# Second token half's projection overlapped with the last attention unit: PSUM bank map, LayerNorm statistics, xn2 order and last expert weight load rearranged

A Trainium2 kernel in raw Bass, reviewed for correctness before it was run.

## The reference

~~~python
import numpy as np
import jax
import jax.numpy as jnp
def _softmax(x, axis=-1):
    return jax.nn.softmax(x, axis=axis)
def _gelu(x):
    return jax.nn.gelu(x, approximate=True)
def _silu(x):
    return jax.nn.silu(x)
def _sigmoid(x):
    return jax.nn.sigmoid(x)
def _layernorm(x, axis=-1, eps=1e-05):
    m = jnp.mean(x, axis=axis, keepdims=True)
    v = jnp.var(x, axis=axis, keepdims=True)
    return (x - m) / jnp.sqrt(v + eps)
def _scatter_add(tgt, idx, src, axis=0):
    return tgt.at[idx].add(src)
def _segment_sum(src, seg, n):
    return jax.ops.segment_sum(src, seg, n)
kernel_name = 'mk_seq_preln_d1_jaxref_r8_412ad1'
def setup_inputs(seed: int=0):
    np.random.seed(seed)
    _w = jnp.asarray
    def _L0_attn_setup():
        import jax, jax.numpy as jnp
        import numpy as np
        HIDDEN = 256
        N_HEADS = 16
        HEAD_DIM = HIDDEN // N_HEADS
        def rotate_half(x):
            x1, x2 = jnp.split(x, 2, axis=-1)
            return jnp.concatenate([-x2, x1], axis=-1)
        key = jax.random.key(seed)
        k0, k1, k2, k3, k4 = jax.random.split(key, 5)
        B, S = (1, 256)
        scale = 1.0 / np.sqrt(HIDDEN)
        return {'hidden_states': jax.random.normal(k0, (B, S, HIDDEN), dtype=jnp.float32), 'Wq': jax.random.normal(k1, (HIDDEN, HIDDEN), dtype=jnp.float32) * scale, 'Wk': jax.random.normal(k2, (HIDDEN, HIDDEN), dtype=jnp.float32) * scale, 'Wv': jax.random.normal(k3, (HIDDEN, HIDDEN), dtype=jnp.float32) * scale, 'Wo': jax.random.normal(k4, (HIDDEN, HIDDEN), dtype=jnp.float32) * scale, 'gate': jnp.zeros((1, N_HEADS, 1, 1), dtype=jnp.float32)}
    _L0_attn_in = _L0_attn_setup()
    def _L0_ffn_setup():
        import jax, jax.numpy as jnp
        import numpy as np
        B, S, H, F, E, K = (2, 128, 256, 688, 8, 2)
        key = jax.random.key(seed)
        k0, k1, k2, k3, k4 = jax.random.split(key, 5)
        x = jax.random.normal(k0, (B, S, H), dtype=jnp.float32)
        router_w = jax.random.normal(k1, (E, H), dtype=jnp.float32) * 0.02
        gate_w = jax.random.normal(k2, (E, F, H), dtype=jnp.float32) * 0.02
        up_w = jax.random.normal(k3, (E, F, H), dtype=jnp.float32) * 0.02
        down_w = jax.random.normal(k4, (E, H, F), dtype=jnp.float32) * 0.02
        return {'x': x, 'router_w': router_w, 'gate_w': gate_w, 'up_w': up_w, 'down_w': down_w}
    _L0_ffn_in = _L0_ffn_setup()
    _d = {'L0_attn_hidden_states': _L0_attn_in['hidden_states'], 'L0_attn_Wq': _L0_attn_in['Wq'], 'L0_attn_Wk': _L0_attn_in['Wk'], 'L0_attn_Wv': _L0_attn_in['Wv'], 'L0_attn_Wo': _L0_attn_in['Wo'], 'L0_attn_gate': _L0_attn_in['gate'], 'L0_ffn_router_w': _L0_ffn_in['router_w'], 'L0_ffn_gate_w': _L0_ffn_in['gate_w'], 'L0_ffn_up_w': _L0_ffn_in['up_w'], 'L0_ffn_down_w': _L0_ffn_in['down_w']}
    _x0 = _d['L0_attn_hidden_states']
    _d['L0_attn_hidden_states'] = jax.random.normal(jax.random.fold_in(jax.random.key(seed), 1), (1, 1024, 256), dtype=_x0.dtype)
    del _x0
    return _d
def reference(L0_attn_hidden_states, L0_attn_Wq, L0_attn_Wk, L0_attn_Wv, L0_attn_Wo, L0_attn_gate, L0_ffn_router_w, L0_ffn_gate_w, L0_ffn_up_w, L0_ffn_down_w):
    def _L0_attn_ref(hidden_states, Wq, Wk, Wv, Wo, gate):
        import jax, jax.numpy as jnp
        import numpy as np
        HIDDEN = 256
        N_HEADS = 16
        HEAD_DIM = HIDDEN // N_HEADS
        def rotate_half(x):
            x1, x2 = jnp.split(x, 2, axis=-1)
            return jnp.concatenate([-x2, x1], axis=-1)
        B, S, H = hidden_states.shape
        q = hidden_states @ Wq.T
        k = hidden_states @ Wk.T
        v = hidden_states @ Wv.T
        inv_freq = 1.0 / 10000.0 ** (jnp.arange(0, H, 2, dtype=jnp.float32) / H)
        t = jnp.arange(S, dtype=jnp.float32)
        freqs = t[:, None] * inv_freq[None, :]
        emb = jnp.concatenate([freqs, freqs], axis=-1)[None]
        cos, sin = (jnp.cos(emb), jnp.sin(emb))
        q = q * cos + rotate_half(q) * sin
        k = k * cos + rotate_half(k) * sin
        def split_heads(x):
            return x.reshape(B, S, N_HEADS, HEAD_DIM).transpose(0, 2, 1, 3)
        q, k, v = (split_heads(q), split_heads(k), split_heads(v))
        k_feat = jax.nn.elu(k) + 1.0
        memory = jnp.einsum('bhsd,bhse->bhde', k_feat, v)
        norm_term = k_feat.sum(axis=2)
        q_feat = jax.nn.elu(q) + 1.0
        mem_out = jnp.einsum('bhsd,bhde->bhse', q_feat, memory)
        denom = jnp.einsum('bhsd,bhd->bhs', q_feat, norm_term)[..., None]
        mem_out = mem_out / denom
        scale = 1.0 / jnp.sqrt(jnp.float32(HEAD_DIM))
        scores = jnp.einsum('bhqd,bhkd->bhqk', q, k) * scale
        attn = jnp.einsum('bhqk,bhkd->bhqd', jax.nn.softmax(scores, axis=-1), v)
        g = jax.nn.sigmoid(gate)
        combined = g * mem_out + (1.0 - g) * attn
        combined = combined.transpose(0, 2, 1, 3).reshape(B, S, H)
        return combined @ Wo.T
    def _L0_ffn_ref(x, router_w, gate_w, up_w, down_w):
        import jax, jax.numpy as jnp
        import numpy as np
        B, S, H, F, E, K = (2, 128, 256, 688, 8, 2)
        b, s, h = x.shape
        xf = x.reshape(-1, h)
        logits = xf @ router_w.T
        top_v, top_i = jax.lax.top_k(logits, K)
        probs = jax.nn.softmax(top_v.astype(jnp.float32), axis=-1).astype(logits.dtype)
        combine = jnp.sum(jax.nn.one_hot(top_i, E, dtype=x.dtype) * probs[..., None], axis=1)
        g = jnp.einsum('th,efh->etf', xf, gate_w)
        u = jnp.einsum('th,efh->etf', xf, up_w)
        y = jnp.einsum('etf,ehf->eth', jax.nn.silu(g) * u, down_w)
        out = jnp.einsum('te,eth->th', combine, y)
        return out.reshape(b, s, h)
    x = L0_attn_hidden_states
    x = x + _L0_attn_ref(_layernorm(x, axis=-1), L0_attn_Wq, L0_attn_Wk, L0_attn_Wv, L0_attn_Wo, L0_attn_gate)
    x = x + _L0_ffn_ref(_layernorm(x, axis=-1), L0_ffn_router_w, L0_ffn_gate_w, L0_ffn_up_w, L0_ffn_down_w)
    return x
_drawn_inputs = setup_inputs
def setup_inputs(seed=0):
    import zlib
    import numpy as np
    out = dict(_drawn_inputs(seed))
    spreads = {'L0_attn_gate': (0.0, 0.8)}
    factors = {'L0_ffn_router_w': 3.276,
     'L0_ffn_gate_w': 2.879,
     'L0_ffn_up_w': 2.855,
     'L0_ffn_down_w': 2.86}
    for name, (base, spread) in spreads.items():
        noise = np.random.default_rng([zlib.crc32(name.encode()), seed]).standard_normal(out[name].shape)
        drawn = base * np.exp(spread * noise) if base else spread * noise
        out[name] = jnp.asarray(drawn.astype(out[name].dtype))
    for name, factor in factors.items():
        out[name] = (out[name] * factor).astype(out[name].dtype)
    return out
~~~

## The kernel before

This version passed the check below.

Parts that the change does not touch are left out, as marked.

~~~python
from contextlib import ExitStack
import concourse.bass as bass
from concourse import mybir
from concourse.alu_op_type import AluOpType as ALU
import numpy as np
ACT = mybir.ActivationFunctionType
F32, BF16, U32, I32 = mybir.dt.float32, mybir.dt.bfloat16, mybir.dt.uint32, mybir.dt.int32
AX = mybir.AxisListType
P = 128
T, H, NH = 1024, 256, 16
HD = H // NH
TT, HB = T // P, H // P
HALF = T // 2
E, F, K = 8, 688, 2
FB = [P, P, P, P, 88, 88]
FO = [sum(FB[:i]) for i in range(len(FB))]
FN = F // 2
NTILE = (K * T + E * (P - 1)) // P
PAIRS = (NTILE - 1) // 2
NSLOT = (E * T) + P
ROW = H + 2
EPS = 1e-5
NQ = NH // 4
UNITS = 2 * NQ
STEPS = 32
GROUPS = 6
QPART = [0, 0, 1, 1, 0, 2]
KPART = [0, 1, 0, 1, 2, 0]
SROWS = GROUPS * HD
LEAD = 44
PEEL = 11
C_ID, C_MASK, C_TRI, C_LTI, C_J, C_IOTA = 0, 128, 256, 384, 448, 512
C_EVEN = C_IOTA + E
C_ROW0 = C_EVEN + PAIRS
C_PAD = C_ROW0 + NTILE + 1
C_TOK = C_PAD + 1
C_LIST = C_TOK + TT
C_TAU = C_LIST + E
NCONST = C_TAU + (NTILE + 1) * E
def constants():
# ... lines 41 to 47 left out
    c[:, C_J:C_J + E * E] = np.tile(np.arange(T // P) * P, E)
# ... lines 49 to 58 left out
def block_kernel(nc, x_d, w_d, rope_d, const_d, gate_d, router_d, gu_d, dn_d, out_d):
    ctx = ExitStack()
    with ctx:
        WORDS = 53200
        mem = ctx.enter_context(nc.sbuf_tensor("mem", [P, WORDS], F32))
        psum = ctx.enter_context(nc.psum_tensor("psum", [P, 8, 512], F32))
# ... lines 65 to 74 left out
        G = 0
# ... lines 76 to 92 left out
        A = E * HB * 2 * F
# ... lines 94 to 176 left out
        parts_d = nc.dram_tensor("parts_d", [2, 3, H, T], BF16).ap()
        xg_d = nc.dram_tensor("xg_d", [NSLOT, ROW], F32).ap()
        sum_d = nc.dram_tensor("sum_d", [T + P, H], F32).ap()
        def sem(name):
            return ctx.enter_context(nc.semaphore(name))
# ... lines 182 to 206 left out
        combT_ps, combT_ready, wo_ps, x2_ready, xn2_ready, row_ready, xn2T_ps, xn2T_ready = (sem(n) for n in
            ("combT_ps", "combT_ready", "wo_ps", "x2_ready", "xn2_ready", "row_ready", "xn2T_ps", "xn2T_ready"))
        lg_ps, lg_read, top_ready, pexp_ready, chosen_ready, rank_ps, slot_ready, expert_ready = (sem(n) for n in
            ("lg_ps", "lg_read", "top_ready", "pexp_ready", "chosen_ready", "rank_ps", "slot_ready", "expert_ready"))
        sum_init, scattered = sem("sum_init"), sem("scattered")
        gu_in, dn_in = sem("gu_in"), sem("dn_in")
        xg_in = [sem("xg_in0"), sem("xg_in1")]
        xgT_ps, xgT_ready, gu_ps, silu_ready, hid_ready = (sem(n) for n in
# ... lines 215 to 218 left out
        QK_IDX = [(0, 0), (0, 1), (1, 0), (1, 1)]
# ... lines 220 to 224 left out
        ALL = STEPS * UNITS
        def attention(eng, steps):
            for t in range(PEEL):
                steps(0, t)
            with eng.Fori(0, NQ // 2) as i:
                for t in range(PEEL, 2 * STEPS + PEEL):
                    steps(i, t)
            for t in range(PEEL, NQ * STEPS):
                steps(NQ // 2, t)
        LW = P + 8
        LIN = [list(range(g, min(g + 3, HB * TT))) for g in range(0, HB * TT, 3)]
        LIN_BANK = [4, 5, 6, 7, 6, 7]
        def bank(hf, idx):
            return idx if hf else 7
        POST = {NQ * STEPS + n: w for n, w in {
            13: ("combT", 0), 14: ("copy", 0), 15: ("combT", 1), 16: ("copy", 1),
            18: ("wo", 0), 19: ("add", 0), 27: ("wo", 1), 28: ("add", 1), 31: ("norm", 0),
            STEPS + 12: ("xn2T", 2), STEPS + 13: ("copy", 2), STEPS + 14: ("xn2T", 3),
            STEPS + 15: ("copy", 3), STEPS + 17: ("logits", 0), STEPS + 18: ("choose", 0),
            STEPS + 20: ("top", 0), STEPS + 28: ("rank", 0), STEPS + 29: ("place", 0)}.items()}
        def place(i, t):
            return 2 * i + t // STEPS, t % STEPS, 2 * STEPS * i + t
        block = ctx.enter_context(nc.Block())
        @block.sync
        def _(sp):
            for i in range(4):
                sp.dma_start(x[:, 2 * i:2 * i + 2, :], x_v[:, 2 * i:2 * i + 2, :]).then_inc(x_in[i], 16)
                if i == 1:
                    sp.dma_start(const, const_d).then_inc(const_in, 16)
            sp.dma_start(wqkv[:, 1], w_d[:, 1]).then_inc(w_in[1], 16)
            sp.dma_start(wo, w_d[:, 3]).then_inc(wo_in, 16)
            sp.dma_start(router, router_d).then_inc(router_in, 16)
            def parts_out(i):
# ... lines 258 to 261 left out
            def k_stack(qd, done):
                for g in range(GROUPS):
                    src = parts_d[0, KPART[g]].rearrange("(q j r) t -> q r j t", j=4, r=HD)[qd]
                    sp.dma_start(kst[g * HD:(g + 1) * HD, qd], src).then_inc(done, 16)
            def q_stack(qd, hf, sl):
                for g in range(GROUPS):
                    src = parts_d[1, QPART[g]].rearrange("(q j r) t -> q r j t", j=4, r=HD)[qd]
                    sp.dma_start(qst[g * HD:(g + 1) * HD, sl], src[:, :, cols(hf)]).then_inc(q_in, 16)
            def max_rows(u, sl):
                sp.wait_ge(mT_ready, u + 1)
                for s in range(2):
                    dst = qst[SROWS + s:SROWS + s + 1, sl].rearrange("p j q -> p (j q)")
                    sp.dma_start(dst, mT[16 * s:16 * s + 16]).then_inc(mrow_in, 16)
            for i in range(3):
# ... lines 276 to 290 left out
            with sp.Fori(1, NQ + 1) as u:
                sp.wait_ge(exp_ready, STEPS * u)
                sp.wait_ge(q_in, 16 * GROUPS * (u + 3))
                q_stack(u - 1, 1, (u + 3) % 4)
# ... lines 295 to 301 left out
            sp.dma_start(sum_d[T:], x[:, 0]).then_inc(sum_init, 16)
            sp.wait_ge(scattered, 16 * K * TT)
            sp.wait_ge(expert_ready, 2)
            def load_xg(t, par):
# ... lines 306 to 321 left out
        def _(pool):
# ... lines 323 to 331 left out
            for i, (w, hf) in enumerate(QK_IDX):
                o, c = (kT, qT)[w], cols(hf)
                pool.wait_ge(rope_mul, i + 1)
                nc.gpsimd.tensor_tensor(o[:, 0, c], tmp[:, 0], tmp[:, 1], ALU.subtract)
                nc.gpsimd.tensor_tensor(o[:, 1, c], tmp[:, 2], tmp[:, 3], ALU.add).then_inc(rope_ready, 1)
            tv = tmp.rearrange("p (b h) c -> p b (h c)", b=HB)
            for i, dst in enumerate((kfeat, qfeat)):
                pool.wait_ge(relu_ready, i + 1)
                pool.wait_ge(nexp_ready, i + 1)
                if i == 1:
                    pool.wait_ge(v_ps, 4)
                nc.gpsimd.tensor_tensor(dst, relu, tv, ALU.add).then_inc(feat_ready, 1)
            def stage_v(u, sl, qd):
                c = qd % 2 * 4 * HD
# ... lines 346 to 350 left out
            pool.wait_ge(xg_set, 1)
            pool.wait_ge(lin_ps, len(LIN))
            for i in range(4):
                pool.wait_ge(part_out[i], 48)
            def fill(lo, hi):
                pool.dma_start(xg_d[lo:hi].rearrange("(n p) h -> p n h", p=P),
                               xn2[:, 0, 0:1].to_broadcast([P, (hi - lo) // P, ROW])).then_inc(xg_filled, 16)
            for e in range(E):
                for m in range(2):
                    pool.wait_ge(av_ps, 4 * (e - e % 2) + 2 * (e % 2) + m + 1)
                    if m == 0:
                        fill(e * T, (e + 1) * T)
                    elif e < E - 1:
                        pool.dma_start(gu[:, e], gu_d[:, e]).then_inc(gu_in, 16)
                    else:
                        fill(E * T, NSLOT)
                if e in (2, 4, 6):
                    u = e // 2 + 1
                    stage_v(u, u % 2, u % NQ)
            pool.wait_ge(av_ps, 8 * NQ)
            stage_v(NQ + 1, (NQ + 1) % 2, 1)
            def scatter(hf):
                pool.wait_ge(slot_ready, hf + 1)
# ... lines 374 to 378 left out
            reciprocal_root(slice(0, 4), 5)
            for u in (UNITS - 2, UNITS - 1):
                pool.wait_ge(av_ps, 8 * (u - 1))
                stage_v(u, u % 2, u % NQ)
            pool.wait_ge(xg_filled, 16 * (E + 1))
            scatter(0)
            pool.wait_ge(sct_ps, ALL)
            for c, (o, n) in enumerate(zip(FO, FB)):
                pool.dma_start(dn[0:n, c], dn_d[o:o + n]).then_inc(dn_in, 16)
            reciprocal_root(slice(4, 8), 6)
            scatter(1)
            pool.dma_start(gu[:, E - 1], gu_d[:, E - 1]).then_inc(gu_in, 16)
            pool.wait_ge(sum_init, 48)
            def add_y(t, par):
                pool.wait_ge(y_ready, t + 1)
                pool.sem_inc(y_taken, 1)
                pool.indirect_dma_start(
                    out=sum_d, out_offset=bass.IndirectOffsetOnAxis(ap=meta_y[:, par, 1:2], axis=0),
                    in_=yt[:, par], in_offset=None, compute_op=ALU.add).then_inc(y_added, 16)
                pool.wait_ge(y_added, 16 * t + 16)
            pool.wait_ge(expert_ready, 2)
# ... lines 400 to 406 left out
        def _(act):
# ... lines 408 to 411 left out
            act.wait_ge(gate_in, 16)
            nc.scalar.activation(gate_e, gate, ACT.Exp, scale=-1.0).then_inc(gexp_ready, 1)
            for hf in range(2):
                for b in range(HB):
                    act.wait_ge(xnT_ps, 2 * hf + b + 1)
                    nc.scalar.copy(xnT[:, b, cols(hf)], psum[:, 2 * hf + b]).then_inc(xnT_ready, 1)
            for i, (w, hf) in enumerate(QK_IDX):
                act.wait_ge(rope_ready, i + 1)
                nc.scalar.copy(parts[:, w, 0, :, cols(hf)], (kT, qT)[w][:, :, cols(hf)]).then_inc(hi_ready, 1)
                if i == 2:
                    act.wait_ge(v_ps, 2)
# ... lines 423 to 425 left out
                act.wait_ge(res_ready, i + 1)
                nc.scalar.copy(parts[:, w, 1, :, cols(hf)], resid[:, i % 2]).then_inc(mid_ready, 1)
                if i == 2:
                    act.wait_ge(v_ps, 4)
# ... lines 430 to 432 left out
            for i in range(2):
                act.wait_ge(rope_mul, 4) if i == 0 else act.wait_ge(feat_ready, 1)
                nc.scalar.activation(relu, (kT, qT)[i], ACT.Relu).then_inc(relu_ready, 1)
                act.wait_ge(neg_ready, i + 1)
                nc.scalar.activation(tmp, tmp, ACT.Exp).then_inc(nexp_ready, 1)
            for i in range(4):
                b, g = i // 2, i % 2
                act.wait_ge(kft_ps, i + 1)
                nc.scalar.copy(kfeat_tok[:, 4 * g:4 * g + 4, b * P:(b + 1) * P],
                               psum[:, 4 + i].rearrange("p (n c) -> p n c", n=4)).then_inc(kft_ready, 1)
            def turned_copy(hf, n):
                if n < 2:
                    act.wait_ge(combT_ps, 2 * hf + n + 1)
                    nc.scalar.copy(combT[:, n], psum[:, bank(hf, n)]).then_inc(combT_ready, 1)
                else:
                    act.wait_ge(xn2T_ps, 2 * hf + n - 1)
                    nc.scalar.copy(xn2T[:, n - 2], psum[:, bank(hf, n + 2)]).then_inc(xn2T_ready, 1)
            def second_exp(hf):
                act.wait_ge(top_ready, hf + 1)
                nc.scalar.activation(pw_e, pw_d, ACT.Exp).then_inc(pexp_ready, 1)
            def osb_copy(u, par):
                act.wait_ge(av_ps, 8 * u + 8)
                nc.scalar.copy(osb[:, par], psum[:, 6]).then_inc(osb_ready, 1)
            def steps(i, t):
                u, r, n = place(i, t)
                if t % 4 == 0 and t >= 8:
                    act.wait_ge(av_ps, 16 * i + t // 4 - 1)
                act.wait_ge(sct_ps, n + 1)
                nc.scalar.activation(prob[:, t % 8], psum[:, 4 + t % 2], ACT.Exp,
                                     scale=HD ** -0.5).then_inc(exp_ready, 1)
                if r == 3 and t > 3:
                    osb_copy(u - 1, (t // STEPS - 1) % 2)
                if isinstance(n, int) and n in POST:
                    f, k = POST[n]
                    if f == "copy":
                        turned_copy(0, k)
                    if f == "top":
                        second_exp(0)
            attention(act, steps)
            osb_copy(7, 1)
            turned_copy(1, 0)
            turned_copy(1, 1)
            turned_copy(1, 2)
            turned_copy(1, 3)
            second_exp(1)
            def silu(t, par):
                act.wait_ge(gu_ps, t + 1)
                nc.scalar.activation(act_g[:, par].rearrange("p (b c) -> p b c", b=2),
                                     psum[:, 0:2, 0:FN], ACT.Silu).then_inc(silu_ready, 1)
            def weigh(t, par):
# ... lines 483 to 496 left out
            weigh(2 * pairs, 0)
        @block.vector
        def _(dve):
            V = nc.vector
            chain = [0]
            def link(ins):
                chain[0] += 1
                ins.then_inc(dve_step, 1)
                dve.wait_ge(dve_step, chain[0])
            def moments(lo, hi):
                for n in range(lo, hi):
                    ins = V.bn_stats(stat[:, n], x[:, n])
                link(ins)
                for n in range(lo, hi):
                    ins = V.bn_aggr(mv[:, n], stat[:, n])
                link(ins)
                V.tensor_scalar(rstd[:, lo:hi], mv[:, lo:hi, 1], EPS, None, ALU.add).then_inc(var_ready, 1)
            def normalise(i):
                dve.wait_ge(rstd_ready, i + 1)
                for n in (2 * i, 2 * i + 1):
                    V.tensor_scalar(xn[:, n], x[:, n], mv[:, n, 0:1], rstd[:, n:n + 1],
                                    ALU.subtract, ALU.mult).then_inc(xn_ready, 1)
            two = float(np.array(0xBF80BF80, np.uint32).view(np.float32))
            V.memset(mem[SROWS:SROWS + 2, A:A + 2 * NQ * T], two).then_inc(kst_set, 1)
            for i in range(4):
                dve.wait_ge(x_in[i], 16)
                moments(2 * i, 2 * i + 2)
                if i:
                    normalise(i - 1)
            normalise(3)
            dve.wait_ge(const_in, 16)
            V.tensor_copy(ident_b, ident).then_inc(identb_ready, 1)
            V.tensor_copy(tri_b, const[:, C_TRI:C_TRI + P])
            V.memset(ones_b, 1.0)
            V.memset(xn2[:, 0, 0, 0:H + 1], 0.0)
            V.tensor_copy(xn2[:, 0, 0, H + 1:ROW].bitcast(U32), const[:, C_PAD:C_PAD + 1]).then_inc(xg_set, 1)
            dve.wait_ge(gexp_ready, 1)
            link(V.tensor_scalar(gate_1, gate_e, 1.0, None, ALU.add))
            link(V.reciprocal(gate, gate_1))
            for k in range(2):
                V.tensor_copy(gate_2[:, k], gate)
            link(V.tensor_tensor(omg, gate, gate_e, ALU.mult))
            dve.wait_ge(rope_in, 16)
            def split(i):
# ... lines 541 to 559 left out
            def score_side(i, t):
                u, s, _ = place(i, t)
                par, k, pair = t // STEPS % 2, s // 2, STEPS * i + t // 2
                if s % 2:
                    dve.wait_ge(sc_ps, pair + 1)
                    V.tensor_reduce(mx[:, par, k:k + 1], banks(2 * (k % 2), 2), AX.X, ALU.max).then_inc(max_ready, 1)
                if s == STEPS - 1:
                    dve.wait_ge(max_ready, pair + 1)
                    V.tensor_copy(mhl[:, 0], mx[:, par]).then_inc(mhl_ready, 1)
                    dve.wait_ge(mhl_ready, 2 * u + 1)
# ... lines 570 to 610 left out
            def mix(u, qd, hf):
                o = psum[:, 7].rearrange("p (b j c) -> p b j c", b=4, j=4)
                dve.wait_ge(oT_ps, u + 1)
                V.reciprocal(den_r, o[:, :, :, HD]).then_inc(oT_read, 1)
                dve.wait_ge(oT_read, 4 * u + 1)
                om = omg.rearrange("p (q j) -> p q j", q=NQ)[:, qd]
                V.tensor_tensor(den_g, den_r, om.unsqueeze(1).to_broadcast([P, 4, 4]), ALU.mult).then_inc(oT_read, 1)
                dve.wait_ge(oT_read, 4 * u + 2)
                dst = comb.rearrange("p n (q c) -> p q n c", q=NQ)[:, qd]
                V.tensor_tensor(dst.rearrange("p n (j c) -> p n j c", c=HD), o[:, :, :, 0:HD],
                                den_g.unsqueeze(3).to_broadcast([P, 4, 4, HD]), ALU.mult).then_inc(oT_read, 1)
                dve.wait_ge(oT_read, 4 * u + 3)
                src = lin[:, 4 * hf:4 * hf + 4].rearrange("p n (q c) -> p q n c", q=NQ)[:, qd]
                V.tensor_tensor(dst, dst, src, ALU.add).then_inc(oT_read, 1)
            def add_x(hf, n):
                dve.wait_ge(wo_ps, 2 * hf + n + 1)
                c = slice(4 * hf + 2 * n, 4 * hf + 2 * n + 2)
                V.tensor_tensor(x[:, c], x[:, c], psum[:, bank(hf, 2 + n)].rearrange("p (n c) -> p n c", n=2),
                                ALU.add).then_inc(x2_ready, 1)
                dve.wait_ge(x2_ready, 2 * hf + n + 1)
            def second_norm(hf):
                dve.wait_ge(rstd_ready, 5 + hf)
                if hf:
                    dve.wait_ge(scattered, 16 * K * 4)
                else:
                    dve.wait_ge(xg_filled, 16 * (E + 1))
                for n in range(4):
                    m = 4 * hf + n
                    for k in range(K):
                        V.tensor_scalar(xn2[:, n, k, 0:H], x[:, m], mv[:, m, 0:1], rstd[:, m:m + 1],
                                        ALU.subtract, ALU.mult).then_inc(xn2_ready, 1)
            def choose(hf):
                dve.wait_ge(lg_ps, hf + 1)
                V.tensor_copy(lg, psum[:, bank(hf, 6), 0:4 * E].rearrange("p (n e) -> p n e", e=E)).then_inc(lg_read, 1)
                dve.wait_ge(lg_read, hf + 1)
                for n in range(4):
                    ins = V.max(top[:, n], lg[:, n])
                link(ins)
                V.tensor_tensor(pw_d, top[:, :, 1], top[:, :, 0], ALU.subtract).then_inc(top_ready, 1)
                for n in range(4):
                    ins = V.max_index(topi[:, n], top[:, n], lg[:, n])
                link(ins)
                link(V.tensor_copy(topf, topi[:, :, 0:K]))
                iota = const[:, C_IOTA:C_IOTA + E].unsqueeze(1).to_broadcast([P, 4, E])
                for k in range(K):
                    ins = V.tensor_tensor(onehot[:, k], topf[:, :, k:k + 1].to_broadcast([P, 4, E]), iota, ALU.is_equal)
                link(ins)
                V.tensor_tensor(chosen[:, 4 * hf:4 * hf + 4], onehot[:, 0], onehot[:, 1], ALU.add).then_inc(chosen_ready, 1)
            def place_rows(hf):
                dve.wait_ge(pexp_ready, hf + 1)
                link(V.tensor_scalar(pw_s, pw_e, 1.0, None, ALU.add))
                link(V.reciprocal(xn2[:, :, 0, H], pw_s))
                V.tensor_tensor(xn2[:, :, 1, H], xn2[:, :, 0, H], pw_e, ALU.mult)
                for k in range(K):
                    V.tensor_copy(xn2[:, :, k, H + 1].bitcast(U32), const[:, C_TOK + 4 * hf:C_TOK + 4 * hf + 4])
                dve.wait_ge(rank_ps, hf + 1)
                link(V.tensor_tensor(pos, psum[:, bank(hf, 7), 0:4 * E].rearrange("p (n e) -> p n e", e=E),
                                     const[:, C_LIST:C_LIST + E].unsqueeze(1).to_broadcast([P, 4, E]), ALU.add))
                for k in range(K):
                    ins = V.tensor_tensor(sel[:, k], onehot[:, k], pos, ALU.mult)
                link(ins)
                link(V.tensor_reduce(slot_f, sel, AX.X, ALU.add))
                V.tensor_copy(slot[:, hf], slot_f).then_inc(slot_ready, 1)
            def steps(i, t):
                u, r, n = place(i, t)
                if t in (2, 4):
                    lin_scale(3 + t // 2)
                if not (isinstance(n, int) and n + LEAD >= ALL):
                    score_side(i, t + LEAD)
                elif n + LEAD == ALL + 5:
                    max_turned(UNITS - 1)
                if r == 10 and t > 10:
                    unit = u - 1
                    mix(unit, (u + 3) % NQ, 0 if not isinstance(n, int) or unit < NQ else 1)
                if isinstance(n, int) and n in POST:
                    f, k = POST[n]
                    if f == "add":
                        add_x(0, k)
                        if k == 1:
                            moments(0, 4)
                    if f == "norm":
                        second_norm(0)
                    if f == "choose":
                        choose(0)
                    if f == "place":
                        place_rows(0)
            attention(dve, steps)
            mix(UNITS - 1, NQ - 1, 1)
            add_x(1, 0)
            add_x(1, 1)
            moments(4, 8)
            second_norm(1)
            choose(1)
            place_rows(1)
            link(V.tensor_copy(cnt, psum[:, 5, 0:E]))
            link(V.tensor_tensor(cmp, cnt.unsqueeze(2).to_broadcast([P, E, E]),
                                 const[:, C_J:C_J + E * E].rearrange("p (e j) -> p e j", e=E), ALU.is_gt))
            link(V.tensor_reduce(tiles, cmp, AX.X, ALU.add))
            link(V.tensor_tensor(cmp, tiles.unsqueeze(1).to_broadcast([P, E, E]),
                                 const[:, C_LTI:C_LTI + E * E].rearrange("p (e j) -> p e j", e=E), ALU.mult))
            link(V.tensor_reduce(cum, cmp, AX.X, ALU.add))
            link(V.tensor_tensor(even, cum[:, E - 1:E].to_broadcast([P, PAIRS]), const[:, C_EVEN:C_EVEN + PAIRS], ALU.is_ge))
            link(V.tensor_reduce(pairs_f, even, AX.X, ALU.add))
            V.tensor_copy(pairs_i, pairs_f)
            link(V.tensor_tensor(tau, cum.unsqueeze(1).to_broadcast([P, NTILE + 1, E]),
                                 const[:, C_TAU:].rearrange("p (n e) -> p n e", e=E), ALU.is_le))
            V.tensor_reduce(ex_f, tau, AX.X, ALU.add)
            link(V.tensor_tensor(tau_n, tau, tiles.unsqueeze(1).to_broadcast([P, NTILE + 1, E]), ALU.mult))
            link(V.tensor_reduce(ex_n, tau_n, AX.X, ALU.add))
            V.tensor_scalar(ex_i, ex_f, float(E - 1), None, ALU.min).then_inc(expert_ready, 1)
            link(V.scalar_tensor_tensor(out=ex_r, in0=ex_n, scalar=-float(P), in1=const[:, C_ROW0:C_ROW0 + NTILE + 1],
                                        op0=ALU.mult, op1=ALU.add))
            link(V.scalar_tensor_tensor(out=ex_n, in0=ex_f, scalar=float(T), in1=ex_r, op0=ALU.mult, op1=ALU.add))
            V.tensor_scalar(row_i, ex_n, float(E * T), None, ALU.min).then_inc(expert_ready, 1)
            def xgT_copy(t, par):
# ... lines 726 to 757 left out
        def _(pe):
            def mm(*a, **k):
                return nc.tensor.matmul(*a, **k)
            pe.wait_ge(const_in, 16)
# ... lines 762 to 800 left out
            def lin_out(j):
# ... lines 802 to 808 left out
                for k, g in enumerate(LIN[j]):
                    n, b = g // HB, g % HB
                    ins = mm(psum[:, LIN_BANK[j], k * LW:(k + 1) * LW], qfeat[:, b, n * P:(n + 1) * P],
                             state[:, b], start=True, stop=True)
                ins.then_inc(lin_ps, 1)
            def score(i, t):
                u, s, _ = place(i, t)
                k, kh = s // 2, s % 2
                j, qb = k // 4, k % 4
                pair = STEPS * i + t // 2
                if s == 0:
                    pe.wait_ge(q_in, 16 * GROUPS * (u + 1))
                if kh == 0 and t >= 4:
                    pe.wait_ge(max_ready, pair - 1)
                ins = mm(psum[:, 2 * (k % 2) + kh], qst[0:SROWS, u % 4, j, qb * P:(qb + 1) * P],
                         kst[0:SROWS, u % NQ, j, cols(kh)], start=True, stop=True)
                if kh:
                    ins.then_inc(sc_ps, 1)
            def turn_max(u, first=False):
                pe.wait_ge(mhl_ready, 2 * u + 2)
                nc.tensor.transpose(psum[0:32, 7, 0:P // 2].bitcast(BF16),
                                    mhl.rearrange("p s k -> p (s k)"), ident_b).then_inc(mT_ps, 1)
            def score_t(i, t):
                u, r, n = place(i, t)
                kb, j = r // 4, r % 4
                if r == 0:
                    pe.wait_ge(mrow_in, 32 * (u + 1))
                if t >= 2:
                    pe.wait_ge(exp_ready, n - 1)
                mm(psum[:, 4 + t % 2], kst[0:SROWS + 2, u % NQ, j, kb * P:(kb + 1) * P],
                   qst[0:SROWS + 2, u % 4, j], start=True, stop=True).then_inc(sct_ps, 1)
            def product(i, g):
                u, kb = 2 * i + g // 8, g % 8
                pe.wait_ge(exp_ready, 2 * STEPS * i + 4 * g + 4)
                if kb == 0:
                    if g:
                        pe.wait_ge(osb_ready, u)
                    pe.wait_ge(v_staged, u + 1)
                for j in range(4):
                    ins = mm(psum[32 * j:32 * j + 32, 6], vst[:, g // 8 % 2, kb, j], prob[:, (4 * g + j) % 8],
                             start=(kb == 0), stop=(kb == 7), skip_group_check=True)
                ins.then_inc(av_ps, 1)
            def turn_o(u, par):
                pe.wait_ge(osb_ready, u + 1)
                pe.wait_ge(mT_ready, u + 2 if not isinstance(u, int) else min(u + 2, UNITS))
                if isinstance(u, int) and u == NQ:
                    pe.wait_ge(x2_ready, 2)
                if isinstance(u, int) and u == NQ + 1:
                    pe.wait_ge(slot_ready, 1)
                for b in range(4):
                    ins = nc.tensor.transpose(psum[:, 7, b * P:(b + 1) * P], osb[:, par, b * P:(b + 1) * P], ident)
                ins.then_inc(oT_ps, 1)
            def post(hf, f, k):
                if f == "combT":
                    pe.wait_ge(oT_read, 4 * (4 * hf + 4))
                    if k == 1 and not hf:
                        pe.wait_ge(combT_ready, 1)
                    for n in range(4):
                        ins = nc.tensor.transpose(psum[:, bank(hf, k), n * P:(n + 1) * P],
                                                  comb[:, n, k * P:(k + 1) * P], ident)
                    ins.then_inc(combT_ps, 1)
                if f == "wo":
                    pe.wait_ge(combT_ready, 2 * hf + 2)
                    pe.wait_ge(wo_in, 16)
                    if k and not hf:
                        pe.wait_ge(mT_ready, NQ + 2)
                    for n in range(2):
                        for b in range(HB):
                            ins = mm(psum[:, bank(hf, 2 + k), n * H:(n + 1) * H],
                                     combT[:, b, (2 * k + n) * P:(2 * k + n + 1) * P], wo[:, b],
                                     start=(b == 0), stop=(b == HB - 1))
                    ins.then_inc(wo_ps, 1)
                if f == "xn2T":
                    b = k - 2
                    pe.wait_ge(xn2_ready, 8 * (hf + 1))
                    if not hf:
                        pe.wait_ge(xn2T_ready, 1) if b else pe.wait_ge(oT_read, 4 * (NQ + 1))
                    for n in range(4):
                        ins = nc.tensor.transpose(psum[:, bank(hf, 4 + b), n * P:(n + 1) * P],
                                                  xn2[:, n, 0, b * P:(b + 1) * P], ident)
                    ins.then_inc(xn2T_ps, 1)
                if f == "logits":
                    pe.wait_ge(xn2T_ready, 2 * hf + 2)
                    pe.wait_ge(router_in, 16)
                    for n in range(4):
                        for b in range(HB):
                            ins = mm(psum[:, bank(hf, 6), n * E:(n + 1) * E], xn2T[:, b, n * P:(n + 1) * P],
                                     router[:, b], start=(b == 0), stop=(b == HB - 1))
                    ins.then_inc(lg_ps, 1)
                if f == "rank":
                    if not hf:
                        pe.wait_ge(mT_ready, NQ + 3)
                    pe.wait_ge(chosen_ready, hf + 1)
                    o = psum[:, bank(hf, 7), 0:4 * E]
                    c = chosen[:, 4 * hf:4 * hf + 4].rearrange("p n e -> p (n e)")
                    mm(o, tri_b, c, start=True, stop=False)
                    for n in range(4 * hf + 3):
                        m = max(n - 4 * hf + 1, 0)
                        ins = mm(o[:, m * E:].rearrange("p (n e) -> p n e", e=E), ones_b,
                                 chosen[:, n:n + 1].to_broadcast([P, 4 - m, E]), start=False,
                                 stop=(n == 4 * hf + 2))
                    if hf:
                        for n in range(TT):
                            ins = mm(psum[:, 5, 0:E], ones_b, chosen[:, n], start=(n == 0), stop=(n == TT - 1))
                    ins.then_inc(rank_ps, 1)
            pe.wait_ge(kst_set, 1)
            pe.wait_ge(identb_ready, 1)
            pe.wait_ge(v_ready, 4)
            pe.wait_ge(k0_in, 16 * GROUPS)
            for s in range(LEAD):
                score(0, s)
                if s in (20, 22, 24, 26):
                    lin_turn((s - 20) // 4, (s - 20) // 2 % 2)
# ... lines 922 to 930 left out
            def steps(i, t):
                u, r, n = place(i, t)
                score_t(i, t)
                if not (isinstance(n, int) and n + LEAD >= ALL):
                    score(i, t + LEAD)
                if t in (1, 3):
                    lin_out(4 + t // 2)
                if t == 4:
                    pe.wait_ge(lin_ready, 5)
                if t % 4 == 1 and t > 1:
                    product(i, t // 4 - 1)
                if r == 8 and t > 8:
                    turn_o(u - 1, (t // STEPS - 1) % 2)
                if (t + LEAD) % STEPS == 3:
                    m = 2 * i + (t + LEAD) // STEPS - 1
                    if not (isinstance(n, int) and n + LEAD > ALL + 3):
                        pe.wait_ge(oT_read, 4 * (m - 1))
                        pe.wait_ge(lin_ready, 6)
                        if isinstance(m, int) and m == NQ + 1:
                            pe.wait_ge(x2_ready, 1)
                        if isinstance(m, int) and m == NQ + 2:
                            pe.wait_ge(lg_read, 1)
                        turn_max(m)
                if isinstance(n, int) and n in POST:
                    post(0, *POST[n])
            attention(pe, steps)
            product(NQ // 2, NQ * STEPS // 4 - 1)
            pe.wait_ge(oT_read, 4 * (UNITS - 1))
            turn_o(UNITS - 1, 1)
            for f, k in (("combT", 0), ("combT", 1), ("wo", 0), ("wo", 1), ("xn2T", 2), ("xn2T", 3),
                         ("logits", 0), ("rank", 0)):
                post(1, f, k)
            def load_expert(t):
                return pe.value_load(ex_i[0:1, bass.ts(t, 1)], min_val=0, max_val=E - 1)
            def gate_up(t, par, e, first=False):
                pe.wait_ge(xgT_ready, t + 1)
                if not first:
                    pe.wait_ge(hid_ready, t)
                for c in range(4):
                    for b in range(HB):
                        ins = mm(psum[:, c, 0:FN], xgT[:, par, b], gu[:, e, b, c * FN:(c + 1) * FN],
                                 start=(b == 0), stop=(b == HB - 1))
                ins.then_inc(gu_ps, 1)
# ... lines 974 to 984 left out
            def down(t, par, e):
                pe.wait_ge(hidT_ready, t + 1)
                pe.wait_ge(y_ready, t)
                for c, n in enumerate(FB):
                    ins = mm(psum[:, 6, 0:H], hidT[0:n, par, c], dn[0:n, c, e], start=(c == 0),
                             stop=(c == len(FB) - 1))
                ins.then_inc(y_ps, 1)
# ... lines 992 to 995 left out
            turn_x(1, 1)
            pe.wait_ge(gu_in, 16 * E)
            gate_up(0, 0, load_expert(0), first=True)
            turn_hidden(0, 0)
            pe.wait_ge(dn_in, 16 * len(FB))
            with pe.Fori(0, PAIRS) as i:
                with pe.If_lt(pe.to_reg(i), pairs):
# ... lines 1003 to 1009 left out
def kernel(**inputs):
# ... lines 1011 to 1029 left out
    args = [nc.dram_tensor(n, a.shape, mybir.dt.from_np(a.dtype), kind="ExternalInput").ap()
            for n, a in arrays.items()]
    args.append(nc.dram_tensor("out", [1, T, H], F32, kind="ExternalOutput").ap())
# ... lines 1033 to 1035 left out
~~~

## The change

The tail after attention is serial for the second half of the tokens, so the change pulls part of it into the last attention unit. That unit's transposed scores move to banks 0 to 3, which the max pass has left, and banks 4 and 5 then take the first transpose of `comb` and the first contraction block of the output projection. The LayerNorm statistics are taken right after each residual add. The first copy of the normalised rows is written before the second so its transposes can start sooner, and the last expert's gate/up weights load once the second half's router logits are done.

~~~diff
--- before.py
+++ after.py
@@ -234,15 +234,20 @@
         LW = P + 8
         LIN = [list(range(g, min(g + 3, HB * TT))) for g in range(0, HB * TT, 3)]
         LIN_BANK = [4, 5, 6, 7, 6, 7]
         def bank(hf, idx):
-            return idx if hf else 7
+            return (4, 0, 5, 4, 1, 2, 3, 6)[idx] if hf else 7
+        LAST = STEPS * (UNITS - 1)
+        def score_bank(n, t):
+            return n % 4 if isinstance(n, int) and n >= LAST else 4 + t % 2
         POST = {NQ * STEPS + n: w for n, w in {
-            13: ("combT", 0), 14: ("copy", 0), 15: ("combT", 1), 16: ("copy", 1),
-            18: ("wo", 0), 19: ("add", 0), 27: ("wo", 1), 28: ("add", 1), 31: ("norm", 0),
-            STEPS + 12: ("xn2T", 2), STEPS + 13: ("copy", 2), STEPS + 14: ("xn2T", 3),
-            STEPS + 15: ("copy", 3), STEPS + 17: ("logits", 0), STEPS + 18: ("choose", 0),
-            STEPS + 20: ("top", 0), STEPS + 28: ("rank", 0), STEPS + 29: ("place", 0)}.items()}
+            13: (0, "combT", 0), 14: (0, "copy", 0), 15: (0, "combT", 1), 16: (0, "copy", 1),
+            18: (0, "wo", 0), 19: (0, "add", 0), 27: (0, "wo", 1), 28: (0, "add", 1), 31: (0, "norm", 0),
+            STEPS + 12: (0, "xn2T", 2), STEPS + 13: (0, "copy", 2), STEPS + 14: (0, "xn2T", 3),
+            STEPS + 15: (0, "copy", 3), STEPS + 17: (0, "logits", 0), STEPS + 18: (0, "choose", 0),
+            STEPS + 20: (0, "top", 0), STEPS + 28: (0, "rank", 0), STEPS + 29: (0, "place", 0),
+            3 * STEPS + 13: (1, "combT", 0), 3 * STEPS + 15: (1, "copy", 0),
+            3 * STEPS + 19: (1, "wo", 0), 3 * STEPS + 23: (1, "wo", 1)}.items()}
         def place(i, t):
             return 2 * i + t // STEPS, t % STEPS, 2 * STEPS * i + t
         block = ctx.enter_context(nc.Block())
         @block.sync
@@ -385,10 +390,11 @@
             pool.wait_ge(sct_ps, ALL)
             for c, (o, n) in enumerate(zip(FO, FB)):
                 pool.dma_start(dn[0:n, c], dn_d[o:o + n]).then_inc(dn_in, 16)
             reciprocal_root(slice(4, 8), 6)
+            pool.wait_ge(lg_ps, 2)
+            pool.dma_start(gu[:, E - 1], gu_d[:, E - 1]).then_inc(gu_in, 16)
             scatter(1)
-            pool.dma_start(gu[:, E - 1], gu_d[:, E - 1]).then_inc(gu_in, 16)
             pool.wait_ge(sum_init, 48)
             def add_y(t, par):
                 pool.wait_ge(y_ready, t + 1)
                 pool.sem_inc(y_taken, 1)
@@ -457,21 +463,20 @@
                 u, r, n = place(i, t)
                 if t % 4 == 0 and t >= 8:
                     act.wait_ge(av_ps, 16 * i + t // 4 - 1)
                 act.wait_ge(sct_ps, n + 1)
-                nc.scalar.activation(prob[:, t % 8], psum[:, 4 + t % 2], ACT.Exp,
+                nc.scalar.activation(prob[:, t % 8], psum[:, score_bank(n, t)], ACT.Exp,
                                      scale=HD ** -0.5).then_inc(exp_ready, 1)
                 if r == 3 and t > 3:
                     osb_copy(u - 1, (t // STEPS - 1) % 2)
                 if isinstance(n, int) and n in POST:
-                    f, k = POST[n]
+                    hf, f, k = POST[n]
                     if f == "copy":
-                        turned_copy(0, k)
+                        turned_copy(hf, k)
                     if f == "top":
                         second_exp(0)
             attention(act, steps)
             osb_copy(7, 1)
-            turned_copy(1, 0)
             turned_copy(1, 1)
             turned_copy(1, 2)
             turned_copy(1, 3)
             second_exp(1)
@@ -502,12 +507,9 @@
             def link(ins):
                 chain[0] += 1
                 ins.then_inc(dve_step, 1)
                 dve.wait_ge(dve_step, chain[0])
-            def moments(lo, hi):
-                for n in range(lo, hi):
-                    ins = V.bn_stats(stat[:, n], x[:, n])
-                link(ins)
+            def spreads(lo, hi):
                 for n in range(lo, hi):
                     ins = V.bn_aggr(mv[:, n], stat[:, n])
                 link(ins)
                 V.tensor_scalar(rstd[:, lo:hi], mv[:, lo:hi, 1], EPS, None, ALU.add).then_inc(var_ready, 1)
@@ -519,9 +521,12 @@
             two = float(np.array(0xBF80BF80, np.uint32).view(np.float32))
             V.memset(mem[SROWS:SROWS + 2, A:A + 2 * NQ * T], two).then_inc(kst_set, 1)
             for i in range(4):
                 dve.wait_ge(x_in[i], 16)
-                moments(2 * i, 2 * i + 2)
+                for n in (2 * i, 2 * i + 1):
+                    ins = V.bn_stats(stat[:, n], x[:, n])
+                link(ins)
+                spreads(2 * i, 2 * i + 2)
                 if i:
                     normalise(i - 1)
             normalise(3)
             dve.wait_ge(const_in, 16)
@@ -627,17 +632,21 @@
                 c = slice(4 * hf + 2 * n, 4 * hf + 2 * n + 2)
                 V.tensor_tensor(x[:, c], x[:, c], psum[:, bank(hf, 2 + n)].rearrange("p (n c) -> p n c", n=2),
                                 ALU.add).then_inc(x2_ready, 1)
                 dve.wait_ge(x2_ready, 2 * hf + n + 1)
+                for m in range(c.start, c.stop):
+                    ins = V.bn_stats(stat[:, m], x[:, m])
+                if n == 1:
+                    link(ins)
             def second_norm(hf):
                 dve.wait_ge(rstd_ready, 5 + hf)
                 if hf:
                     dve.wait_ge(scattered, 16 * K * 4)
                 else:
                     dve.wait_ge(xg_filled, 16 * (E + 1))
-                for n in range(4):
-                    m = 4 * hf + n
-                    for k in range(K):
+                for k in range(K):
+                    for n in range(4):
+                        m = 4 * hf + n
                         V.tensor_scalar(xn2[:, n, k, 0:H], x[:, m], mv[:, m, 0:1], rstd[:, m:m + 1],
                                         ALU.subtract, ALU.mult).then_inc(xn2_ready, 1)
             def choose(hf):
                 dve.wait_ge(lg_ps, hf + 1)
@@ -682,13 +691,13 @@
                 if r == 10 and t > 10:
                     unit = u - 1
                     mix(unit, (u + 3) % NQ, 0 if not isinstance(n, int) or unit < NQ else 1)
                 if isinstance(n, int) and n in POST:
-                    f, k = POST[n]
+                    _, f, k = POST[n]
                     if f == "add":
                         add_x(0, k)
                         if k == 1:
-                            moments(0, 4)
+                            spreads(0, 4)
                     if f == "norm":
                         second_norm(0)
                     if f == "choose":
                         choose(0)
@@ -697,13 +706,13 @@
             attention(dve, steps)
             mix(UNITS - 1, NQ - 1, 1)
             add_x(1, 0)
             add_x(1, 1)
-            moments(4, 8)
+            spreads(4, 8)
             second_norm(1)
             choose(1)
             place_rows(1)
-            link(V.tensor_copy(cnt, psum[:, 5, 0:E]))
+            link(V.tensor_copy(cnt, psum[:, 0, 0:E]))
             link(V.tensor_tensor(cmp, cnt.unsqueeze(2).to_broadcast([P, E, E]),
                                  const[:, C_J:C_J + E * E].rearrange("p (e j) -> p e j", e=E), ALU.is_gt))
             link(V.tensor_reduce(tiles, cmp, AX.X, ALU.add))
             link(V.tensor_tensor(cmp, tiles.unsqueeze(1).to_broadcast([P, E, E]),
@@ -832,11 +841,15 @@
                 u, r, n = place(i, t)
                 kb, j = r // 4, r % 4
                 if r == 0:
                     pe.wait_ge(mrow_in, 32 * (u + 1))
-                if t >= 2:
+                if isinstance(n, int) and n >= LAST + 4:
+                    pe.wait_ge(exp_ready, n - 3)
+                elif isinstance(n, int) and n >= LAST:
+                    pe.wait_ge(max_ready, STEPS // 2 * UNITS)
+                elif t >= 2:
                     pe.wait_ge(exp_ready, n - 1)
-                mm(psum[:, 4 + t % 2], kst[0:SROWS + 2, u % NQ, j, kb * P:(kb + 1) * P],
+                mm(psum[:, score_bank(n, t)], kst[0:SROWS + 2, u % NQ, j, kb * P:(kb + 1) * P],
                    qst[0:SROWS + 2, u % 4, j], start=True, stop=True).then_inc(sct_ps, 1)
             def product(i, g):
                 u, kb = 2 * i + g // 8, g % 8
                 pe.wait_ge(exp_ready, 2 * STEPS * i + 4 * g + 4)
@@ -857,31 +870,40 @@
                     pe.wait_ge(slot_ready, 1)
                 for b in range(4):
                     ins = nc.tensor.transpose(psum[:, 7, b * P:(b + 1) * P], osb[:, par, b * P:(b + 1) * P], ident)
                 ins.then_inc(oT_ps, 1)
+            def project(hf, k, blocks):
+                for n in range(2):
+                    for b in blocks:
+                        ins = mm(psum[:, bank(hf, 2 + k), n * H:(n + 1) * H],
+                                 combT[:, b, (2 * k + n) * P:(2 * k + n + 1) * P], wo[:, b],
+                                 start=(n == b == 0), stop=(b == HB - 1), skip_group_check=True)
+                return ins
             def post(hf, f, k):
                 if f == "combT":
-                    pe.wait_ge(oT_read, 4 * (4 * hf + 4))
-                    if k == 1 and not hf:
-                        pe.wait_ge(combT_ready, 1)
+                    if hf:
+                        pe.wait_ge(oT_read, 4 * (NQ + 2 * k + 2))
+                        pe.wait_ge(exp_ready, LAST)
+                    else:
+                        pe.wait_ge(oT_read, 4 * NQ)
+                        if k:
+                            pe.wait_ge(combT_ready, 1)
                     for n in range(4):
                         ins = nc.tensor.transpose(psum[:, bank(hf, k), n * P:(n + 1) * P],
                                                   comb[:, n, k * P:(k + 1) * P], ident)
                     ins.then_inc(combT_ps, 1)
                 if f == "wo":
-                    pe.wait_ge(combT_ready, 2 * hf + 2)
+                    blocks = range(HB) if not hf else (0,)
+                    pe.wait_ge(combT_ready, 2 * hf + len(blocks))
                     pe.wait_ge(wo_in, 16)
                     if k and not hf:
                         pe.wait_ge(mT_ready, NQ + 2)
-                    for n in range(2):
-                        for b in range(HB):
-                            ins = mm(psum[:, bank(hf, 2 + k), n * H:(n + 1) * H],
-                                     combT[:, b, (2 * k + n) * P:(2 * k + n + 1) * P], wo[:, b],
-                                     start=(b == 0), stop=(b == HB - 1))
-                    ins.then_inc(wo_ps, 1)
+                    ins = project(hf, k, blocks)
+                    if not hf:
+                        ins.then_inc(wo_ps, 1)
                 if f == "xn2T":
                     b = k - 2
-                    pe.wait_ge(xn2_ready, 8 * (hf + 1))
+                    pe.wait_ge(xn2_ready, 8 * hf + 4)
                     if not hf:
                         pe.wait_ge(xn2T_ready, 1) if b else pe.wait_ge(oT_read, 4 * (NQ + 1))
                     for n in range(4):
                         ins = nc.tensor.transpose(psum[:, bank(hf, 4 + b), n * P:(n + 1) * P],
@@ -908,9 +930,9 @@
                                  chosen[:, n:n + 1].to_broadcast([P, 4 - m, E]), start=False,
                                  stop=(n == 4 * hf + 2))
                     if hf:
                         for n in range(TT):
-                            ins = mm(psum[:, 5, 0:E], ones_b, chosen[:, n], start=(n == 0), stop=(n == TT - 1))
+                            ins = mm(psum[:, 0, 0:E], ones_b, chosen[:, n], start=(n == 0), stop=(n == TT - 1))
                     ins.then_inc(rank_ps, 1)
             pe.wait_ge(kst_set, 1)
             pe.wait_ge(identb_ready, 1)
             pe.wait_ge(v_ready, 4)
@@ -951,15 +973,18 @@
                         if isinstance(m, int) and m == NQ + 2:
                             pe.wait_ge(lg_read, 1)
                         turn_max(m)
                 if isinstance(n, int) and n in POST:
-                    post(0, *POST[n])
+                    post(*POST[n])
             attention(pe, steps)
             product(NQ // 2, NQ * STEPS // 4 - 1)
             pe.wait_ge(oT_read, 4 * (UNITS - 1))
             turn_o(UNITS - 1, 1)
-            for f, k in (("combT", 0), ("combT", 1), ("wo", 0), ("wo", 1), ("xn2T", 2), ("xn2T", 3),
-                         ("logits", 0), ("rank", 0)):
+            post(1, "combT", 1)
+            pe.wait_ge(combT_ready, 4)
+            for k in range(2):
+                project(1, k, (1,)).then_inc(wo_ps, 1)
+            for f, k in (("xn2T", 2), ("xn2T", 3), ("logits", 0), ("rank", 0)):
                 post(1, f, k)
             def load_expert(t):
                 return pe.value_load(ex_i[0:1, bass.ts(t, 1)], min_val=0, max_val=E - 1)
             def gate_up(t, par, e, first=False):
~~~

## The check

The check is the build for the chip, then a run in the instruction-level simulator with its race detector on. The run must end, and the outputs must be finite and agree with the reference within bounds. The ways it can end:

A. it passes
B. a data race: two accesses to the same memory (SBUF, PSUM or DRAM) that nothing orders, a PSUM bank conflict among them
C. a semaphore race: a wait that different increments can meet, or an increment or clear that is not ordered with a wait and can change what the wait sees
D. deadlock or hang: instructions wait on each other for ever, whether the build finds the cycle, the simulator stops, or the run times out
E. NaN or inf turns up in an output or on the way
F. wrong values: finite, but they differ from the reference by more than the check allows
G. a read of memory that was never written or still holds another tile's data, or an access out of bounds
H. the build refuses the kernel: no space, an operand or instruction that the hardware rules do not allow, or a check of the builder such as low-precision accumulation
I. the chip stops the program with an error

## The review, before the run

**Score banks, last unit.** `score` writes banks 0–3 for the last time at n = 211, because `n + LEAD < ALL`. DVE makes one `max_ready` increment per pair, 16 × 8 = 128 in all. Steps 224–227 wait for `STEPS // 2 * UNITS` = 128, so the count is reachable and final. From 228 on, bank n % 4 was last read by the exp of n − 4, which `exp_ready >= n - 3` covers. ACT uses the same `score_bank(n, t)`. In the Fori body n is symbolic, so both engines stay on `4 + t % 2`.

**Banks 4 and 5.** The last exps on them are n = 222 and 223, covered by `pe.wait_ge(exp_ready, LAST)`.
- `combT` 0 goes to bank 4 at n = 237. ACT copies it at 239, making `combT_ready` 3.
- `wo` 0 takes bank 5 at 243 and `wo` 1 takes bank 4 at 247. Both wait for 2 + 1 = 3, so bank 4 has been read before it is rewritten.

**Inputs of the early transpose.** Columns 0–127 of `comb` are quarters 0 and 1, units 4 and 5. `4 * (NQ + 2)` = 24 is exactly the count after `mix(5)`, at DVE step 202. `mix(6)` and `mix(7)` write columns 128–255, which interleave but are disjoint. The second transpose waits for 32.

**Split accumulation.** `start=(n == b == 0)` sets start once per bank. On the Trainium skill's PSUM page, a start matmul clears the written bits of the whole 2 KiB bank in the quadrants it writes. The n = 1, b = 0 matmul therefore overwrites, and both b = 1 matmuls add. A second start would have dropped the open n = 0 sum. No other matmul touches banks 4 or 5 between the two calls. `wo_ps` reaches 2 + 2 = 4, as `add_x` expects.

**Tail banks.**
- `combT` 1 (bank 0), xn2T (1, 2) and logits (3) follow the last `product`, which waits for `exp_ready` 256.
- Bank 0 takes the counts after `combT_ready` 4. DVE reads `psum[:, 0, 0:E]` there. `gate_up` rewrites bank 0 only after `xgT_ready`, from a DVE copy issued later.
- Rank uses bank 6 after `osb_ready` 8, already awaited by `turn_o(7)`. Readers and writers share `bank()`.

**Deadlock.** ACT at 239 waits for `combT_ps` 3 from PE step 237. PE at 243 needs ACT only through 239, whose scores PE has issued. Pool's `lg_ps` 2 needs `rstd_ready` 6 and scatter 0, both earlier in Pool's program. No cycle.

**Statistics.** `add_x` waits on `x2_ready` before `bn_stats`. The link on the last one covers the earlier ones in DVE order, as the old loop did. `var_ready` still counts six.

**xn2.** k is now outer, so counts 4 and 12 mean all four k = 0 rows are written. The transposes read only k = 0. The scatter still waits on `slot_ready`, after all DVE writes.

**Least trusted place: `gu[:, E - 1]`.** It used to load after `slot_ready` 2 and now loads after `lg_ps` 2. The layout is left out, so what it overlays cannot be read. `lg_ps` 2 orders the last reads of `combT`, `wo`, `xn2T` and `router`. It does not order `onehot`, `chosen`, `tri_b`, `ones_b`, `mv`, or the k = 1 normalisation. `combT`, `xn2T` and `wo` take about 2560 of that expert's 2752 words if fp32, and logits is the last reader among them, so the chosen wait fits such an overlay. `gu_in` still reaches 16 × 8.

**Other points.** Every POST tuple is unpacked as three values. DVE and PE ignore tags that are not theirs, and the new keys (237, 239, 243, 247) do not collide with old ones. No shape or dtype changes.

Chances: A 0.80, B 0.09, C 0.01, D 0.03, E 0.01, F 0.03, G 0.01, H 0.01, I 0.01.

Forecast: A

## The result

The version passed the check.

## An earlier try

An earlier version of this change gave wrong values:

~~~text
output 0 (1, 1024, 256): relative error 3.709e-02 (under 2e-2 is asked for); farthest at (0, 528, 158): -0.8205761313438416 for 0.9892537593841553
~~~

From that version to this one:

~~~diff
--- before.py
+++ after.py
@@ -870,19 +870,19 @@
                     pe.wait_ge(slot_ready, 1)
                 for b in range(4):
                     ins = nc.tensor.transpose(psum[:, 7, b * P:(b + 1) * P], osb[:, par, b * P:(b + 1) * P], ident)
                 ins.then_inc(oT_ps, 1)
             def project(hf, k, blocks):
                 for n in range(2):
                     for b in blocks:
                         ins = mm(psum[:, bank(hf, 2 + k), n * H:(n + 1) * H],
                                  combT[:, b, (2 * k + n) * P:(2 * k + n + 1) * P], wo[:, b],
-                                 start=(b == 0), stop=(b == HB - 1), skip_group_check=True)
+                                 start=(n == b == 0), stop=(b == HB - 1), skip_group_check=True)
                 return ins
             def post(hf, f, k):
                 if f == "combT":
                     if hf:
                         pe.wait_ge(oT_read, 4 * (NQ + 2 * k + 2))
                         pe.wait_ge(exp_ready, LAST)
                     else:
                         pe.wait_ge(oT_read, 4 * NQ)
                         if k:
~~~

## Why

The risk in this change is moving work into a unit that is still running. It holds because every bank handed over has a wait on its last reader, and because the split sum starts only once per bank.

**Split projection, decided by the earlier try.** `wo` 0 and `wo` 1 for the second half now issue only block `b = 0`. Block `b = 1` follows after attention, from `project(1, k, (1,))`. Two column groups, n = 0 and n = 1, therefore stay open in one bank at the same time.

The earlier try used `start=(b == 0)`, so the n = 1 matmul started the bank a second time. On the Trainium skill's page "PSUM — Partial Sum Buffer", a start clears the written bits, not the data, of the whole 2 KiB bank in the quadrants it writes. The later n = 0, b = 1 matmul then found its bits clear and overwrote, so block 0 was lost for n = 0. The n = 1 group kept its bits and added.

With k = 0 and 1, the damaged tiles are 4 and 6. The reported farthest point, token 528, lies in tile 4 (512–639) if tokens run in tile order; the view of `x` is left out. That one line is the only difference between the two versions, and `start=(n == b == 0)` passes.

By the code the first half stays right under the old flag. With `range(HB)`, n = 0 is complete before n = 1 starts, and clearing bits does not touch finished data.

**Scores in banks 0 to 3.** LAST is 32 × 7 = 224. The max pass makes 16 × 8 = 128 increments, which `pe.wait_ge(max_ready, STEPS // 2 * UNITS)` waits for. From n = 228, `pe.wait_ge(exp_ready, n - 3)` covers the exp of n − 4, the last reader of the same bank. Keeping `n - 1` would also be safe but would use two banks' depth; a smaller count than `n - 3` would let a score overwrite an unread one (not run).

**Banks 4 and 5.** `combT` 0 is at n = 128 + 96 + 13 = 237. Its `exp_ready` wait for 224 covers the last exps there, n = 222 and 223. The `product` earlier in the same step already waits for 236. ACT copies bank 4 at 239, raising `combT_ready` to 3. The `wo` calls at 243 and 247 wait for `2 * hf + len(blocks)` = 3, so bank 4 has been read before `wo` 1 reuses it.

**Early transpose of `comb`.** The wait is `4 * (NQ + 2 * k + 2)`: 24 for k = 0 and 32 for k = 1. `mix` makes four increments per unit, so 24 means units 0 to 5 are done. Units 4 and 5 fill columns 0–127, which is all that k = 0 reads.

**Order of `xn2`.** With k outermost, the first four increments of each half are the k = 0 rows, so `8 * hf + 4` covers all four tiles. Lowering the wait while keeping n outermost would have covered only two (not run).

**Statistics.** `add_x` waits on `x2_ready` before `bn_stats`. The link after n = 1 covers the earlier ones, which run in order on the same engine, before `bn_aggr`.

**Not settled.** What `gu[:, E - 1]` overlays is in lines left out. The race detector accepted the load after `lg_ps` 2, but which buffer that wait protects cannot be read. The margin under the bound and any gain in time are not shown.

## On a chip

The skill's PSUM page says the chip gives wrong numbers and no error when one group's start clears another's bits; each bank of the split sum begins with one start over all its partitions, so by the code it does not inherit old bits. No hardware run is shown, so accuracy there stays open: the margin left under the 2e-2 bound is not printed. The speed of the new overlap is not shown either.

## The review in hindsight

The forecast was right. The deciding step was the paragraph on the split accumulation, which says: "A second start would have dropped the open n = 0 sum." The earlier try did exactly that and gave wrong values, so the review named the mechanism that separates the two versions before seeing either result.

Its counts hold when redone: 128 for `max_ready`, 24 and 32 for `oT_read`, 3 for `combT_ready` at both `wo` calls, 4 and 12 for `xn2_ready`. It credits the wait on `exp_ready` 224 with freeing banks 4 and 5; that is correct, though the `product` in the same step already waits for 236.

The part on `gu[:, E - 1]` was an inference from buffer sizes over a layout that is left out. The review marked it as the least trusted place and gave B the largest share of the doubt. The pass bears out the chosen wait in the simulator but does not confirm the guessed overlay.

## What to carry to other kernels

When one accumulation loop is split in time, list the groups that are open in each PSUM bank at the split. A start flag that was harmless while each group finished before the next began can then wipe the bits of the group still open. If the start is left to the first matmul issued in the bank, check that this start reaches every partition the other groups write, that the groups use disjoint columns, and that no other matmul touches the bank before the sum is complete. When a bank is handed over early, recompute each wait from the last reader's step number. When a wait is lowered to a partial count, check that the loop order puts the needed writes first.
